# A change to a kernel

A Trainium2 kernel in raw Bass for eight cores. Each change is traced through the code before it is run; then its result is given, and at the end why.

## The inputs

From the reference program:

~~~python
kernel_name = 'mk_prb_d1_jaxref_1024_7e1069'
~~~

The reference program's inputs, by name, type and shape, before any split over the cores:

~~~text
L0_attn_x: float32 [32, 2048, 1024]
L0_attn_Wq: float32 [1024, 1024]
L0_attn_Wk: float32 [1024, 1024]
L0_attn_Wv: float32 [1024, 1024]
L0_attn_Wo: float32 [1024, 1024]
L0_attn_bo: float32 [1024]
L0_ffn_G1_R: float32 [1, 32, 4, 32]
L0_ffn_G2_R: float32 [4, 16, 1, 16]
L0_ffn_G1_I: float32 [1, 32, 4, 32]
L0_ffn_G2_I: float32 [4, 16, 1, 16]
L0_ffn_bias_real: float32 [512]
L0_ffn_bias_imag: float32 [512]
~~~

## The kernel

This version passes the check below. Parts that the changes do not touch are left out, as marked.

~~~python
import contextlib
import numpy as np
import ml_dtypes
import concourse.bass as bass
import concourse.mybir as mybir
from concourse.bass_utils import run_bass_kernel_spmd
F32 = mybir.dt.float32
BF16 = mybir.dt.bfloat16
AF = mybir.ActivationFunctionType
ALU = mybir.AluOpType
BF16NP = ml_dtypes.bfloat16
E = 1024
CH = 128
MC = 4
MAC = CH * MC
EPS = 1e-5
N_CORES = 8
NX = 4
NR = 3
FIRST_SLOT = -15
AHEAD = 8
def _consts():
    s = np.arange(128)[:, None]
    t = np.arange(128)[None, :]
    return {"c_const": np.concatenate([s <= t, s == t], axis=1).astype(BF16NP)}
def build(n_seq, L):
    nc = bass.Bass("TRN2", target_bir_lowering=False)
    CPS = L // CH
    NCH = n_seq * CPS
    NQ = 16 * (NCH // MC)
    x_d = nc.dram_tensor("x", [n_seq, L, E], F32, kind="ExternalInput").ap()
    y_d = nc.dram_tensor("y", [n_seq, L, E], F32, kind="ExternalOutput").ap()
    wk_d = nc.dram_tensor("wk", [8, 128, 8, 128], F32, kind="ExternalInput").ap()
    wq_d = nc.dram_tensor("wq", [8, 128, 8, 128], F32, kind="ExternalInput").ap()
    wv_d = nc.dram_tensor("wv", [2, 128, 8, 512], F32, kind="ExternalInput").ap()
    wo_d = nc.dram_tensor("wo", [2, 128, 8, 512], F32, kind="ExternalInput").ap()
    bo_d = nc.dram_tensor("bo", [E], F32, kind="ExternalInput").ap()
    bf_d = nc.dram_tensor("bf", [E], F32, kind="ExternalInput").ap()
    g1_d = nc.dram_tensor("g1", [128, 1024], F32, kind="ExternalInput").ap()
    g2_d = nc.dram_tensor("g2", [128, 128], F32, kind="ExternalInput").ap()
    const_d = nc.dram_tensor("c_const", [128, 256], BF16, kind="ExternalInput").ap()
    stack = contextlib.ExitStack()
    def sb(name, shape, dt):
        return stack.enter_context(nc.sbuf_tensor(name, shape, dt))
    def ps(name, shape, dt):
        return stack.enter_context(nc.psum_tensor(name, shape, dt))
    def sem(name):
        return stack.enter_context(nc.semaphore(name))
    with stack:
        wk = sb("wk_sb", [128, 8, 8, 128], BF16)
        wq = sb("wq_sb", [128, 8, 8, 128], BF16)
        wv = sb("wv_sb", [128, 2, 8, 512], BF16)
        wo = sb("wo_sb", [128, 2, 8, 512], BF16)
        mR = sb("mR", [128, 4, 512], BF16)
        mD = sb("mD", [128, 4, 512], BF16)
        mP = sb("mP", [128, 4, 512], BF16)
        xd = [sb(f"xd{i}", [128, 4, 128], BF16) for i in range(2)]
        xln = [sb(f"xln{i}", [128, E], F32) for i in range(NX)]
        res = [sb(f"res{i}", [128, E], F32) for i in range(NR)]
        bias = sb("bias", [128, E], F32)
        xn = [sb(f"xn{i}", [128, E], BF16) for i in range(2)]
        xfm = [sb(f"xfm{i}", [128, 8, MAC], BF16) for i in range(3)]
# ... lines 63 to 68 left out
        att = [sb(f"att{i}", [128, E], BF16) for i in range(2)]
# ... lines 70 to 81 left out
        G = [ps(f"G{i}", [128, 512], F32) for i in range(3)]
        K1 = ps("K1", [128, 512], F32)
        T = K1[:, :].bitcast(BF16)
        C = ps("C", [128, 1024], F32)
        S = ps("S", [128, 1024], F32)
        tabA = afm[:, :, :, :].rearrange("p q i t -> p (q i t)").bitcast(F32)
        tabB = xd[0][:, :, :].rearrange("p i t -> p (i t)").bitcast(F32)[:, 0:128]
        lent = xfm[2][:, :, :].rearrange("p i t -> p (i t)").bitcast(F32)
        prod, totR, totI, prod_v = lent[:, 0:512], lent[:, 512:1024], lent[:, 1024:1536], lent[:, 1536:2048]
        totI_v = [res[2][:, 0:512], res[2][:, 512:1024]]
        bf_tmp = res[1]
        l_const = sem("l_const")
        l_bias = sem("l_bias")
        l_tab = sem("l_tab")
        l_wk = [sem(f"l_wk{i}") for i in range(8)]
        l_wq = [sem(f"l_wq{i}") for i in range(4)]
        l_wv = [sem(f"l_wv{i}") for i in range(2)]
        l_wo = [sem(f"l_wo{i}") for i in range(2)]
        l_x = [sem(f"l_x{i}") for i in range(NX)]
# ... lines 101 to 105 left out
        p_xT, p_qk, p_v, p_sc = sem("p_xT"), sem("p_qk"), sem("p_v"), sem("p_sc")
        p_num, p_sd, p_out, p_k = sem("p_num"), sem("p_sd"), sem("p_out"), sem("p_k")
        d_set, d_bn, d_agg, d_nmr = sem("d_set"), sem("d_bn"), sem("d_agg"), sem("d_nmr")
        d_mat = sem("d_mat")
        d_min, d_phi, d_mask = sem("d_min"), sem("d_phi"), sem("d_mask")
        d_den, d_rec, d_att, d_k, d_fin = sem("d_den"), sem("d_rec"), sem("d_att"), sem("d_k"), sem("d_fin")
        a_ln, a_rstd, a_xn, a_exp = sem("a_ln"), sem("a_rstd"), sem("a_xn"), sem("a_exp")
        a_v, a_sh, a_warm, a_xfm = sem("a_v"), sem("a_sh"), sem("a_warm"), sem("a_xfm")
        g_bias, g_mul, g_sum, g_m, g_res = sem("g_bias"), sem("g_mul"), sem("g_sum"), sem("g_m"), sem("g_res")
        g_xd = sem("g_xd")
        slots = range(FIRST_SLOT, NCH + 1)
        def is_chunk(c):
            return 0 <= c < NCH
        def is_first(c):
            return c % CPS == 0
        def group0(s):
            return 4 * (s + 9) if s < -1 else 4 * (s + 5)
        def has_groups(s):
            return (-9 <= s < -1) or (s >= 3 and group0(s) < NQ)
        def last_bank(s):
            return G[0] if is_chunk(s - 1) else G[2]
        def stat_chunk(s):
            return s + 15 if s + 15 < AHEAD else s + 10 if s + 10 >= AHEAD else -1
        def norm_chunk(s):
            return s + 14 if s + 14 < AHEAD else s + 10 if s + 10 >= AHEAD else -1
        def heads66(t):
            return t[:, :].rearrange("p (h w) -> p h w", w=66)
        def sc_pos(h):
            return 8 * (h // 8) + 4 * (h % 2) + (h % 8) // 2
        def cols(c):
            return slice(CH * (c % MC), CH * (c % MC) + CH)
        def nth(c):
            return 16 * (c // 2 + 1)
        def nth_x(c):
            return nth(c - AHEAD)
        def rows(c):
            return c // CPS, slice((c % CPS) * CH, (c % CPS) * CH + CH)
        with nc.Block() as block:
            @block.gpsimd
            def _(gp):
                for i in range(2):
                    gp.dma_start(wk[:, i, :, :], wk_d[i]).then_inc(l_wk[i], 16)
                gp.wait_ge(l_tab, 2 * 16)
                for i in range(2, 8):
                    gp.dma_start(wk[:, i, :, :], wk_d[i]).then_inc(l_wk[i], 16)
                n_mul = n_sum = 0
                for p0 in range(4):
                    for i, total in enumerate((totR, totI) if p0 < 2 else (totR,)):
                        for c in range(4):
                            o = 512 * i + 128 * p0 + 32 * c
                            a = tabA[:, o:o + 32].rearrange("p (b o) -> p b o", o=1).broadcast_to((128, 32, 16))
                            o = 64 * i + 16 * c
                            b = tabB[:, o:o + 16].rearrange("p (o e) -> p o e", o=1).broadcast_to((128, 32, 16))
                            dst = total if c == 0 else prod
                            if n_sum > 0:
                                gp.wait_ge(g_sum, n_sum)
                            gp.tensor_tensor(dst.rearrange("p (b e) -> p b e", e=16), a, b, ALU.mult
                                             ).then_inc(g_mul, 1)
                            n_mul += 1
                            if c > 0:
                                gp.wait_ge(g_mul, n_mul)
                                gp.tensor_tensor(total, total, prod, ALU.add).then_inc(g_sum, 1)
                                n_sum += 1
                        if (p0, i) == (0, 0):
                            for q in range(4):
                                gp.dma_start(wq[:, 2 * q:2 * q + 2, :, :],
                                             wq_d[2 * q:2 * q + 2].rearrange("i p k f -> p i k f")).then_inc(l_wq[q], 16)
                        if (p0, i) == (0, 1):
                            for h in range(2):
                                gp.dma_start(wv[:, h, :, :], wv_d[h]).then_inc(l_wv[h], 16)
                        if (p0, i) == (1, 0):
                            for h in range(2):
                                gp.dma_start(wo[:, h, :, :], wo_d[h]).then_inc(l_wo[h], 16)
                    gp.wait_ge(g_sum, n_sum)
                    if p0 >= 2:
                        gp.wait_ge(d_mat, 7 * (p0 - 1))
                    im = totI if p0 < 2 else totI_v[p0 - 2]
                    gp.tensor_copy(mR[:, p0, :], totR).then_inc(g_m, 1)
                    gp.tensor_tensor(mD[:, p0, :], totR, im, ALU.subtract).then_inc(g_m, 1)
                    gp.tensor_tensor(mP[:, p0, :], totR, im, ALU.add).then_inc(g_m, 1)
                    gp.wait_ge(g_m, 3 * p0 + 3)
                    if p0 == 2:
                        gp.wait_ge(l_bias, 32)
                        gp.tensor_tensor(bias[:, :], bias[:, :], bf_tmp[:, :], ALU.add).then_inc(g_bias, 1)
                gp.wait_ge(g_bias, 1)
                for b in range(NCH):
                    if b < AHEAD:
                        gp.wait_ge(a_xfm, b + 1)
                    else:
                        gp.wait_ge(l_xT[b % 2], nth_x(b))
                    if b >= 2:
                        gp.wait_ge(p_k, b - 1)
                    f = xfm[(b // MC) % 3]
                    gp.tensor_tensor(xd[b % 2][:, :, :], f[:, 0:4, cols(b)], f[:, 4:8, cols(b)], ALU.subtract
                                     ).then_inc(g_xd, 1)
                    gp.wait_ge(l_r[b % NR], 16 * (b // NR + 1))
                    gp.tensor_tensor(res[b % NR][:, :], res[b % NR][:, :], bias[:, :], ALU.add).then_inc(g_res, 1)
            @block.sync
            def _(sp):
                def load_x(k):
                    q, r = rows(k)
                    sp.dma_start(xln[k % NX][:, :], x_d[q, r, :]).then_inc(l_x[k % NX], 16)
                def load_res(b):
                    q, r = rows(b)
                    sp.dma_start(res[b % NR][:, :], x_d[q, r, :]).then_inc(l_r[b % NR], 16)
                sp.dma_start(const[:, :], const_d).then_inc(l_const, 16)
                load_x(0)
                sp.dma_start(tabA, g1_d).then_inc(l_tab, 16)
                sp.dma_start(tabB, g2_d).then_inc(l_tab, 16)
                for k in range(1, NX):
                    load_x(k)
                for s in range(FIRST_SLOT, NCH + 2):
                    b = s - 1
                    if is_chunk(b):
                        sp.wait_ge(d_att, 2 * b + 2)
                        if b == 0:
                            sp.wait_ge(g_m, 12)
                        if b >= 2:
                            sp.wait_ge(p_out, 2 * (b - 2) + 2)
                        sp.dma_start_transpose(afm[:, b % 2, :, :], att[b % 2][:, :]).then_inc(l_aT[b % 2], 16)
                    c = s + 1
                    if is_chunk(c):
                        if c % MC == 0:
                            sp.wait_ge(d_phi, 16 * (c // MC) + 8)
                        if c >= 2:
                            sp.wait_ge(p_sd, c - 1)
                        sp.dma_start_transpose(pk[c % 2][:, :].rearrange("p (i f) -> p i f", f=128),
                                               phk[(c // MC) % 2][:, c % MC, :, :]).then_inc(l_kT[c % 2], 16)
                    k = s + 13
                    if 0 <= k < AHEAD:
                        sp.wait_ge(a_xn, k + 1)
                        load_x(k + NX)
                    k = s + 9
                    if k >= AHEAD and is_chunk(k):
                        sp.wait_ge(a_xn, k + 1)
                        if k == AHEAD:
                            sp.wait_ge(g_m, 12)
                        if k >= 12:
                            sp.wait_ge(p_out, 2 * (k - 12) + 2)
                            sp.wait_ge(g_xd, k - 11)
                        sp.dma_start_transpose(xfm[(k // MC) % 3][:, :, cols(k)], xn[k % 2][:, :]
                                               ).then_inc(l_xT[k % 2], 16)
                        if is_chunk(k + NX):
                            load_x(k + NX)
                    if s == -5:
                        sp.dma_start(bias[:, :], bo_d.rearrange("(o k) -> o k", o=1).broadcast_to((128, E))
                                     ).then_inc(l_bias, 16)
                        sp.dma_start(bf_tmp[:, :], bf_d.rearrange("(o k) -> o k", o=1).broadcast_to((128, E))
                                     ).then_inc(l_bias, 16)
                    if is_chunk(s - 2):
                        q, r = rows(s - 2)
                        sp.wait_ge(d_fin, 2 * (s - 2) + 2)
                        sp.dma_start(y_d[q, r, :], res[(s - 2) % NR][:, :]).then_inc(l_st[(s - 2) % NR], 16)
                    b = s
                    if is_chunk(b):
# ... lines 261 to 267 left out
                for i in range(NR):
                    sp.wait_ge(l_st[i], 16 * len(range(i, NCH, NR)))
            @block.tensor
            def _(pe):
                def project(n, bank):
                    m, g = n // 16, n % 16
                    w = (wk, wq)[g // 8]
                    i = g % 8
                    if g == 0 and m < 2:
                        pe.wait_ge(a_xfm, 4 * m + 4)
                    elif g == 0:
                        pe.wait_ge(l_xT[0], nth_x(4 * m + 2))
                        pe.wait_ge(l_xT[1], nth_x(4 * m + 3))
                    if m == 0:
                        if g < 8:
                            pe.wait_ge(l_wk[i], 16)
                        else:
                            pe.wait_ge(l_wq[i // 2], 16)
                    for kc in range(8):
                        mm = pe.matmul(bank[:, :], w[:, i, kc, :], xfm[m % 3][:, kc, :],
                                       start=(kc == 0), stop=(kc == 7))
                    mm.then_inc(p_qk, 1)
                def values(c, h, bank):
                    if c == 0:
                        pe.wait_ge(l_wv[h], 16)
                    for kc in range(8):
                        mm = pe.matmul(bank[:, :], xfm[(c // MC) % 3][:, kc, cols(c)], wv[:, h, kc, :],
                                       start=(kc == 0), stop=(kc == 7))
                    mm.then_inc(p_v, 1)
                def outputs(b, h, bank):
                    if b == 0:
                        pe.wait_ge(g_m, 12)
                        pe.wait_ge(l_wo[h], 16)
                    f, m = xfm[(b // MC) % 3], (mD, mP)[h]
                    for kc in range(4):
                        pe.matmul(bank[:, :], f[:, (4, 0)[h] + kc, cols(b)], m[:, kc, :], start=(kc == 0), stop=False)
                    if h == 0:
                        pe.wait_ge(l_aT[b % 2], nth(b))
                    for ic in range(8):
                        mm = pe.matmul(bank[:, :], afm[:, b % 2, ic, :], wo[:, h, ic, :], start=False, stop=(ic == 7))
                    mm.then_inc(p_out, 1)
                def shared_product(b):
                    pe.wait_ge(g_xd, b + 1)
                    if b == 0:
                        pe.wait_ge(g_m, 12)
                        pe.wait_ge(a_xfm, AHEAD)
                    else:
                        pe.wait_ge(d_k, 2 * (b - 1) + 2)
                    for kc in range(4):
                        mm = pe.matmul(K1[:, :], xd[b % 2][:, kc, :], mR[:, kc, :], start=(kc == 0), stop=(kc == 3))
                    mm.then_inc(p_k, 1)
                def scores(c, h):
                    a = (c // MC) % 2
                    for j in range(4):
                        for odd in (0, 1):
                            hd = 8 * h + 2 * j + odd
                            lo = 64 * odd
                            mm = pe.matmul(C[:, 512 * odd + 128 * j:512 * odd + 128 * j + 128],
                                           phk[a][lo:lo + 64, c % MC, hd // 2, :],
                                           phq[a][lo:lo + 64, hd // 2, cols(c)], start=True, stop=True)
                    mm.then_inc(p_sc, 1)
# ... lines 329 to 353 left out
                def transposes(k):
                    pe.wait_ge(a_xn, k + 1)
                    if k == 0:
                        pe.wait_ge(l_const, 16)
                    else:
                        pe.wait_ge(a_xfm, k)
                    for i in range(8):
                        t = pe.transpose(T[:, 128 * i:128 * i + 128], xn[k % 2][:, 128 * i:128 * i + 128], ident)
                    t.then_inc(p_xT, 1)
                for s in slots:
                    n = group0(s)
                    new, now, old = s + 1, s, s - 1
                    if has_groups(s):
                        if s == 3:
                            pe.wait_ge(a_v, 2 * (new - 1) + 2)
                        elif s > 3:
                            pe.wait_ge(d_phi, n)
                        elif n >= 4:
                            pe.wait_ge(d_phi, n - 3)
                        project(n, G[0])
                    if is_chunk(new):
# ... lines 375 to 383 left out
                        elif new >= 1:
                            pe.wait_ge(a_v, 2 * (new - 1) + 1)
                        else:
                            pe.wait_ge(d_phi, 4 * AHEAD - 1)
                        values(new, 0, G[1])
                    if has_groups(s):
                        if old >= 1:
                            pe.wait_ge(d_fin, 2 * (old - 1) + 1)
                        elif n >= 4:
                            pe.wait_ge(d_phi, n)
                        project(n + 1, G[2])
                    if is_chunk(new):
                        pe.wait_ge(d_mask, 2 * new + 1)
                        scores(new, 1)
                    if is_chunk(now):
                        pe.wait_ge(l_kT[now % 2], nth(now))
                        pe.wait_ge(a_v, 2 * now + 2)
                        if now > 0:
                            pe.wait_ge(a_sh, 2 * now)
                        state(now)
                    if is_chunk(new):
                        if has_groups(s):
                            pe.wait_ge(d_phi, n + 1)
                        elif new >= 1:
                            pe.wait_ge(a_v, 2 * (new - 1) + 2)
                        else:
                            pe.wait_ge(d_phi, 4 * AHEAD - 3)
                        values(new, 1, G[0])
                    if has_groups(s):
# ... lines 413 to 431 left out
                    if is_chunk(old):
                        if has_groups(s):
                            pe.wait_ge(d_phi, n + 2)
                        elif old >= 1:
                            pe.wait_ge(d_fin, 2 * (old - 1) + 1)
                        else:
                            pe.wait_ge(d_phi, 4 * AHEAD)
                        outputs(old, 0, G[2])
                    if has_groups(s):
                        if not is_chunk(old):
                            pe.wait_ge(d_phi, n + 2)
                        elif is_chunk(new):
                            pe.wait_ge(a_v, 2 * new + 2)
                        project(n + 3, last_bank(s))
                    if is_chunk(now):
                        pe.wait_ge(d_att, 2 * now + 1)
                        numerators(now, 1)
                    if is_chunk(old):
                        if has_groups(s):
                            pe.wait_ge(d_phi, n + 3)
                        elif is_chunk(new):
                            pe.wait_ge(a_v, 2 * new + 1)
                        elif old >= 1:
                            pe.wait_ge(d_fin, 2 * (old - 1) + 2)
                        outputs(old, 1, G[1])
                    if 0 <= s + 14 < AHEAD:
                        transposes(s + 14)
            @block.vector
            def _(dv):
                def stats(k):
                    if k >= 2:
                        dv.wait_ge(a_xn, k - 1)
                        dv.wait_ge(d_agg, k - 1)
                    dv.wait_ge(l_x[k % NX], 16 * (k // NX + 1))
                    x, t = xln[k % NX], st6[k % 2]
                    dv.bn_stats(t[:, 0:6], x[:, 0:512]).then_inc(d_bn, 1)
                    dv.bn_stats(t[:, 6:12], x[:, 512:1024]).then_inc(d_bn, 1)
                    dv.bn_aggr(mv[k % 2][:, 0:2], t[:, :])._wait_ge(d_bn, 2 * k + 2).then_inc(d_agg, 1)
                def mean_by_std(k):
                    i = k % 2
                    dv.scalar_tensor_tensor(nmr[i][:, 0:1], mv[i][:, 0:1], -1.0, rstd[i][:, 0:1],
                                            ALU.mult, ALU.mult)._wait_ge(a_rstd, k + 1).then_inc(d_nmr, 1)
                def phi(n, bank):
                    m, g = n // 16, n % 16
                    if g < 8:
                        dst = phk[m % 2][:, :, g, :]
                    else:
                        dst = phq[m % 2][:, g - 8, :].rearrange("p (j t) -> p j t", t=CH)
                    if m >= 2 and g == 0:
                        dv.wait_ge(p_sc, 8 * (m - 1))
                        dv.wait_ge(l_kT[0], nth(4 * (m - 1) - 2))
                        dv.wait_ge(l_kT[1], nth(4 * (m - 1) - 1))
                    if m >= 2 and g == 8:
                        dv.wait_ge(p_num, 8 * (m - 1))
                    e = esc[n % 4]
                    dv.tensor_scalar(e[:, :], e[:, :], 1.0, None, ALU.min)._wait_ge(a_exp, n + 1).then_inc(d_min, 1)
                    dv.scalar_tensor_tensor(dst, bank[:, :].rearrange("p (j t) -> p j t", t=CH), 0.0,
                                            e[:, :].rearrange("p (j t) -> p j t", t=CH), ALU.max, ALU.add
                                            )._wait_ge(d_min, n + 1).then_inc(d_phi, 1)
                def masked(c, h):
                    if c == 0 and h == 0:
                        dv.wait_ge(l_const, 16)
                    if c >= 2:
                        dv.wait_ge(p_num, 2 * (c - 2) + h + 1)
                    dv.tensor_tensor(
                        sc[c % 2][:, 1024 * h:1024 * h + 1024].rearrange("p (j t) -> p j t", t=128),
                        C[:, :].rearrange("p (j t) -> p j t", t=128),
                        mask.rearrange("p (o t) -> p o t", o=1).broadcast_to((128, 8, 128)),
                        ALU.mult)._wait_ge(p_sc, 2 * c + h + 1).then_inc(d_mask, 1)
                def quotient(c, h):
                    i = 2 * c + h
                    view = C[:, :].rearrange("p (k w) -> p k w", k=2)[:, :, 0:264].rearrange("p k (j w) -> p k j w", w=66)
                    if c >= 2 and h == 0:
                        dv.wait_ge(l_aT[c % 2], nth(c - 2))
                    if i > 0:
                        dv.wait_ge(d_att, i)
                    dv.tensor_scalar(den[:, :].rearrange("p (k j) -> p k j", k=2), view[:, :, :, 64],
                                     EPS, None, ALU.add)._wait_ge(p_num, i + 1).then_inc(d_den, 1)
                    dv.reciprocal(rec[:, :], den[:, :])._wait_ge(d_den, i + 1).then_inc(d_rec, 1)
                    dv.tensor_tensor(
                        att[c % 2][:, 512 * h:512 * h + 512].rearrange("p (k j w) -> p k j w", k=2, w=64),
                        view[:, :, :, 0:64],
                        rec[:, :].rearrange("p (k j o) -> p k j o", k=2, o=1).broadcast_to((128, 2, 4, 64)),
                        ALU.mult)._wait_ge(d_rec, i + 1).then_inc(d_att, 1)
                def finish(b, h, bank):
                    r = res[b % NR][:, 512 * h:512 * h + 512]
                    dv.wait_ge(d_k, 2 * b + h + 1)
                    dv.tensor_tensor(r, bank[:, :], r, ALU.add)._wait_ge(p_out, 2 * b + h + 1).then_inc(d_fin, 1)
                def finish_shared(b, h):
                    r = res[b % NR][:, 512 * h:512 * h + 512]
                    if h == 0:
                        dv.wait_ge(g_res, b + 1)
                    dv.tensor_tensor(r, r, K1[:, :], (ALU.add, ALU.subtract)[h])._wait_ge(p_k, b + 1).then_inc(d_k, 1)
                def matrix_step(j):
                    p0, i = 2 + j // 7, j % 7
                    total = totI_v[p0 - 2]
                    if j == 0:
                        dv.wait_ge(l_tab, 2 * 16)
                    else:
                        dv.wait_ge(d_mat, j)
                    if i == 0 or i % 2 == 1:
                        c = (i + 1) // 2
                        o = 512 + 128 * p0 + 32 * c
                        a = tabA[:, o:o + 32].rearrange("p (b o) -> p b o", o=1).broadcast_to((128, 32, 16))
                        o = 64 + 16 * c
                        b = tabB[:, o:o + 16].rearrange("p (o e) -> p o e", o=1).broadcast_to((128, 32, 16))
                        dst = total if c == 0 else prod_v
                        dv.tensor_tensor(dst.rearrange("p (b e) -> p b e", e=16), a, b, ALU.mult).then_inc(d_mat, 1)
                    else:
                        dv.tensor_tensor(total, total, prod_v, ALU.add).then_inc(d_mat, 1)
# ... lines 542 to 547 left out
                for s in slots:
                    n = group0(s)
                    new, now, old = s + 1, s, s - 1
                    if has_groups(s):
                        phi(n, G[0])
                    if is_chunk(new):
                        masked(new, 0)
                    if has_groups(s):
                        phi(n + 1, G[2])
                    if is_chunk(new):
                        masked(new, 1)
                    if is_chunk(stat_chunk(s)):
                        stats(stat_chunk(s))
                    if -9 <= s < -2:
                        matrix_step(2 * (s + 9))
                    if has_groups(s):
                        phi(n + 2, G[1])
                    if is_chunk(now):
                        quotient(now, 0)
                    if is_chunk(norm_chunk(s)):
                        mean_by_std(norm_chunk(s))
                    if -9 <= s < -2:
                        matrix_step(2 * (s + 9) + 1)
                    if is_chunk(old):
                        finish_shared(old, 0)
                        finish_shared(old, 1)
# ... lines 574 to 577 left out
                        quotient(now, 1)
                    if is_chunk(old):
                        finish(old, 1, G[1])
            @block.scalar
            def _(ac):
                def exps(n, bank):
                    if n >= 4:
                        ac.wait_ge(d_phi, n - 3)
                    ac.activation(esc[n % 4][:, :], bank[:, :], AF.Exp)._wait_ge(p_qk, n + 1).then_inc(a_exp, 1)
                def values_out(c, h, bank):
                    if c >= 2 and h == 0:
                        ac.wait_ge(p_num, 2 * (c - 2) + 2)
                        ac.wait_ge(p_sd, c - 1)
                    ac.copy(heads66(vt[c % 2])[:, 8 * h:8 * h + 8, 0:64],
                            bank[:, :].rearrange("p (h w) -> p h w", w=64)
                            )._wait_ge(p_v, 2 * c + h + 1).then_inc(a_v, 1)
                def shadow(c):
                    if c >= 1:
                        ac.wait_ge(p_num, 2 * (c - 1) + 2)
                    ac.wait_ge(p_sd, c + 1)
                    for odd in (0, 1):
                        lo = 64 * odd
                        dst = heads66(sbf[c % 2])[lo:lo + 64, odd::2, 0:65].rearrange("p (k q) w -> p k q w", k=2)
                        src = S[lo:lo + 64, :].rearrange("p (k w) -> p k w", k=2)[:, :, 0:260]
                        ac.copy(dst, src.rearrange("p k (q w) -> p k q w", w=65)).then_inc(a_sh, 1)
                def inv_std(k):
                    i = k % 2
                    if k >= 2:
                        ac.wait_ge(a_xn, k - 1)
                    ac.activation(lnv[i][:, :], mv[i][:, 1:2], AF.Ln, bias=epsc[:, 0:1], scale=1.0
                                  )._wait_ge(d_agg, k + 1).then_inc(a_ln, 1)
                    ac.activation(rstd[i][:, :], lnv[i][:, :], AF.Exp, bias=0.0, scale=-0.5
                                  )._wait_ge(a_ln, k + 1).then_inc(a_rstd, 1)
                def normalize(k):
                    i = k % 2
                    if k >= AHEAD + 2:
                        ac.wait_ge(l_xT[i], nth_x(k - 2))
                    elif k >= 2:
                        ac.wait_ge(p_xT, k - 1)
                    ac.activation(xn[i][:, :], xln[k % NX][:, :], AF.Identity, bias=nmr[i][:, 0:1],
                                  scale=rstd[i][:, 0:1])._wait_ge(d_nmr, k + 1).then_inc(a_xn, 1)
                def feature_major(k):
                    ac.copy(xfm[(k // MC) % 3][:, :, cols(k)], T.rearrange("p (i t) -> p i t", t=128)
                            )._wait_ge(p_xT, k + 1).then_inc(a_xfm, 1)
                ac.wait_ge(d_set, 7)
                ac.activation(lnv[1][:, :], epsc[:, :], AF.Ln).then_inc(a_warm, 1)
                ac.wait_ge(a_warm, 1)
                for s in slots:
                    n = group0(s)
                    new, now = s + 1, s
                    if has_groups(s):
                        exps(n, G[0])
                    if is_chunk(new):
                        values_out(new, 0, G[1])
# ... lines 632 to 634 left out
                        values_out(new, 1, G[0])
                    if has_groups(s):
                        exps(n + 2, G[1])
                    if is_chunk(stat_chunk(s)):
                        inv_std(stat_chunk(s))
                    if 0 <= s + 13 < AHEAD:
                        feature_major(s + 13)
                    if is_chunk(now):
                        shadow(now)
                    if is_chunk(norm_chunk(s)):
                        normalize(norm_chunk(s))
                    if has_groups(s):
                        exps(n + 3, last_bank(s))
    return nc
def kernel(**inputs):
    def arr(k):
        return np.asarray(inputs[k])
# ... lines 652 to 664 left out
    shared["g2"] = np.tile(np.concatenate(g2, axis=1), (8, 1))
    in_maps = []
    for core in range(N_CORES):
# ... lines 668 to 670 left out
    res = run_bass_kernel_spmd(nc, in_maps, core_ids=list(range(N_CORES)))
    out = np.concatenate([np.asarray(r["y"]) for r in res.results], axis=0)
    return out.astype(np.float32, copy=False)
~~~

## The check

Each version is built for the chip and then run in the instruction-level simulator with its race detector on. The run must end, and the outputs must be finite and agree with the reference within bounds. A version can fail by a data race, a semaphore race, a deadlock, NaN or inf, wrong values, a read of memory that it has not written, or a refusal by the build. The simulator fills memory that was never written with NaN and refuses most reads of bytes that still belong to an earlier tile.

## Change 1, to the kernel above

~~~diff
--- before.py
+++ after.py
@@ -17,7 +17,7 @@
 N_CORES = 8
 NX = 4
 NR = 3
-FIRST_SLOT = -15
+FIRST_SLOT = -13
 AHEAD = 8
 def _consts():
     s = np.arange(128)[:, None]
@@ -84,11 +84,13 @@
         T = K1[:, :].bitcast(BF16)
         C = ps("C", [128, 1024], F32)
         S = ps("S", [128, 1024], F32)
+        S0 = S[:, 0:512]
         tabA = afm[:, :, :, :].rearrange("p q i t -> p (q i t)").bitcast(F32)
         tabB = xd[0][:, :, :].rearrange("p i t -> p (i t)").bitcast(F32)[:, 0:128]
         lent = xfm[2][:, :, :].rearrange("p i t -> p (i t)").bitcast(F32)
         prod, totR, totI, prod_v = lent[:, 0:512], lent[:, 512:1024], lent[:, 1024:1536], lent[:, 1536:2048]
-        totI_v = [res[2][:, 0:512], res[2][:, 512:1024]]
+        real = [totR, totR, totI, att[0][:, :].bitcast(F32)]
+        imag = [totI, att[1][:, :].bitcast(F32), res[2][:, 0:512], res[2][:, 512:1024]]
         bf_tmp = res[1]
         l_const = sem("l_const")
         l_bias = sem("l_bias")
@@ -107,10 +109,10 @@
         p_num, p_sd, p_out, p_k = sem("p_num"), sem("p_sd"), sem("p_out"), sem("p_k")
         d_set, d_bn, d_agg, d_nmr = sem("d_set"), sem("d_bn"), sem("d_agg"), sem("d_nmr")
         d_mat = sem("d_mat")
-        d_min, d_phi, d_mask = sem("d_min"), sem("d_phi"), sem("d_mask")
+        d_min, d_phi, d_mask, d_xfm = sem("d_min"), sem("d_phi"), sem("d_mask"), sem("d_xfm")
         d_den, d_rec, d_att, d_k, d_fin = sem("d_den"), sem("d_rec"), sem("d_att"), sem("d_k"), sem("d_fin")
         a_ln, a_rstd, a_xn, a_exp = sem("a_ln"), sem("a_rstd"), sem("a_xn"), sem("a_exp")
-        a_v, a_sh, a_warm, a_xfm = sem("a_v"), sem("a_sh"), sem("a_warm"), sem("a_xfm")
+        a_v, a_sh, a_warm, a_relu = sem("a_v"), sem("a_sh"), sem("a_warm"), sem("a_relu")
         g_bias, g_mul, g_sum, g_m, g_res = sem("g_bias"), sem("g_mul"), sem("g_sum"), sem("g_m"), sem("g_res")
         g_xd = sem("g_xd")
         slots = range(FIRST_SLOT, NCH + 1)
@@ -123,11 +125,11 @@
         def has_groups(s):
             return (-9 <= s < -1) or (s >= 3 and group0(s) < NQ)
         def last_bank(s):
-            return G[0] if is_chunk(s - 1) else G[2]
-        def stat_chunk(s):
-            return s + 15 if s + 15 < AHEAD else s + 10 if s + 10 >= AHEAD else -1
-        def norm_chunk(s):
-            return s + 14 if s + 14 < AHEAD else s + 10 if s + 10 >= AHEAD else -1
+            return G[0] if is_chunk(s - 1) else S0
+        def first_chunk(s):
+            return s + 13 if s + 13 < AHEAD else -1
+        def late_chunk(s):
+            return s + 10 if s + 10 >= AHEAD else -1
         def heads66(t):
             return t[:, :].rearrange("p (h w) -> p h w", w=66)
         def sc_pos(h):
@@ -143,54 +145,50 @@
         with nc.Block() as block:
             @block.gpsimd
             def _(gp):
-                for i in range(2):
+                gp.wait_ge(l_x[3], 16)
+                for i in range(8):
                     gp.dma_start(wk[:, i, :, :], wk_d[i]).then_inc(l_wk[i], 16)
+                for q in range(4):
+                    gp.dma_start(wq[:, 2 * q:2 * q + 2, :, :],
+                                 wq_d[2 * q:2 * q + 2].rearrange("i p k f -> p i k f")).then_inc(l_wq[q], 16)
                 gp.wait_ge(l_tab, 2 * 16)
-                for i in range(2, 8):
-                    gp.dma_start(wk[:, i, :, :], wk_d[i]).then_inc(l_wk[i], 16)
-                n_mul = n_sum = 0
-                for p0 in range(4):
-                    for i, total in enumerate((totR, totI) if p0 < 2 else (totR,)):
-                        for c in range(4):
-                            o = 512 * i + 128 * p0 + 32 * c
-                            a = tabA[:, o:o + 32].rearrange("p (b o) -> p b o", o=1).broadcast_to((128, 32, 16))
-                            o = 64 * i + 16 * c
-                            b = tabB[:, o:o + 16].rearrange("p (o e) -> p o e", o=1).broadcast_to((128, 32, 16))
-                            dst = total if c == 0 else prod
-                            if n_sum > 0:
-                                gp.wait_ge(g_sum, n_sum)
-                            gp.tensor_tensor(dst.rearrange("p (b e) -> p b e", e=16), a, b, ALU.mult
-                                             ).then_inc(g_mul, 1)
-                            n_mul += 1
-                            if c > 0:
-                                gp.wait_ge(g_mul, n_mul)
-                                gp.tensor_tensor(total, total, prod, ALU.add).then_inc(g_sum, 1)
-                                n_sum += 1
-                        if (p0, i) == (0, 0):
-                            for q in range(4):
-                                gp.dma_start(wq[:, 2 * q:2 * q + 2, :, :],
-                                             wq_d[2 * q:2 * q + 2].rearrange("i p k f -> p i k f")).then_inc(l_wq[q], 16)
-                        if (p0, i) == (0, 1):
-                            for h in range(2):
-                                gp.dma_start(wv[:, h, :, :], wv_d[h]).then_inc(l_wv[h], 16)
-                        if (p0, i) == (1, 0):
-                            for h in range(2):
-                                gp.dma_start(wo[:, h, :, :], wo_d[h]).then_inc(l_wo[h], 16)
+                n_mul = n_sum = n_m = 0
+                blocks = [(0, 0), (0, 1), (1, 0), (2, 0), (3, 0)]
+                for p0, i in blocks:
+                    total = (real, imag)[i][p0]
+                    for c in range(4):
+                        o = 512 * i + 128 * p0 + 32 * c
+                        a = tabA[:, o:o + 32].rearrange("p (b o) -> p b o", o=1).broadcast_to((128, 32, 16))
+                        o = 64 * i + 16 * c
+                        b = tabB[:, o:o + 16].rearrange("p (o e) -> p o e", o=1).broadcast_to((128, 32, 16))
+                        dst = total if c == 0 else prod
+                        if n_sum > 0:
+                            gp.wait_ge(g_sum, n_sum)
+                        gp.tensor_tensor(dst.rearrange("p (b e) -> p b e", e=16), a, b, ALU.mult
+                                         ).then_inc(g_mul, 1)
+                        n_mul += 1
+                        if c > 0:
+                            gp.wait_ge(g_mul, n_mul)
+                            gp.tensor_tensor(total, total, prod, ALU.add).then_inc(g_sum, 1)
+                            n_sum += 1
+                    if (p0, i) == (0, 1):
+                        for h in range(2):
+                            gp.dma_start(wv[:, h, :, :], wv_d[h]).then_inc(l_wv[h], 16)
+                    if (p0, i) == (1, 0):
+                        for h in range(2):
+                            gp.dma_start(wo[:, h, :, :], wo_d[h]).then_inc(l_wo[h], 16)
                     gp.wait_ge(g_sum, n_sum)
-                    if p0 >= 2:
-                        gp.wait_ge(d_mat, 7 * (p0 - 1))
-                    im = totI if p0 < 2 else totI_v[p0 - 2]
-                    gp.tensor_copy(mR[:, p0, :], totR).then_inc(g_m, 1)
-                    gp.tensor_tensor(mD[:, p0, :], totR, im, ALU.subtract).then_inc(g_m, 1)
-                    gp.tensor_tensor(mP[:, p0, :], totR, im, ALU.add).then_inc(g_m, 1)
-                    gp.wait_ge(g_m, 3 * p0 + 3)
-                    if p0 == 2:
-                        gp.wait_ge(l_bias, 32)
-                        gp.tensor_tensor(bias[:, :], bias[:, :], bf_tmp[:, :], ALU.add).then_inc(g_bias, 1)
-                gp.wait_ge(g_bias, 1)
+                    for q in [0] if (p0, i) == (0, 1) else [1, 2, 3] if p0 == 3 else []:
+                        if q > 0:
+                            gp.wait_ge(d_mat, 7 * q)
+                        gp.tensor_copy(mR[:, q, :], real[q]).then_inc(g_m, 1)
+                        gp.tensor_tensor(mD[:, q, :], real[q], imag[q], ALU.subtract).then_inc(g_m, 1)
+                        gp.tensor_tensor(mP[:, q, :], real[q], imag[q], ALU.add).then_inc(g_m, 1)
+                        n_m += 3
+                        gp.wait_ge(g_m, n_m)
                 for b in range(NCH):
                     if b < AHEAD:
-                        gp.wait_ge(a_xfm, b + 1)
+                        gp.wait_ge(d_xfm, b + 1)
                     else:
                         gp.wait_ge(l_xT[b % 2], nth_x(b))
                     if b >= 2:
@@ -198,6 +196,10 @@
                     f = xfm[(b // MC) % 3]
                     gp.tensor_tensor(xd[b % 2][:, :, :], f[:, 0:4, cols(b)], f[:, 4:8, cols(b)], ALU.subtract
                                      ).then_inc(g_xd, 1)
+                    if b == 0:
+                        gp.wait_ge(l_bias, 32)
+                        gp.tensor_tensor(bias[:, :], bias[:, :], bf_tmp[:, :], ALU.add).then_inc(g_bias, 1)
+                        gp.wait_ge(g_bias, 1)
                     gp.wait_ge(l_r[b % NR], 16 * (b // NR + 1))
                     gp.tensor_tensor(res[b % NR][:, :], res[b % NR][:, :], bias[:, :], ALU.add).then_inc(g_res, 1)
             @block.sync
@@ -208,12 +210,12 @@
                 def load_res(b):
                     q, r = rows(b)
                     sp.dma_start(res[b % NR][:, :], x_d[q, r, :]).then_inc(l_r[b % NR], 16)
+                load_x(0)
                 sp.dma_start(const[:, :], const_d).then_inc(l_const, 16)
-                load_x(0)
+                for k in range(1, NX):
+                    load_x(k)
                 sp.dma_start(tabA, g1_d).then_inc(l_tab, 16)
                 sp.dma_start(tabB, g2_d).then_inc(l_tab, 16)
-                for k in range(1, NX):
-                    load_x(k)
                 for s in range(FIRST_SLOT, NCH + 2):
                     b = s - 1
                     if is_chunk(b):
@@ -231,9 +233,11 @@
                             sp.wait_ge(p_sd, c - 1)
                         sp.dma_start_transpose(pk[c % 2][:, :].rearrange("p (i f) -> p i f", f=128),
                                                phk[(c // MC) % 2][:, c % MC, :, :]).then_inc(l_kT[c % 2], 16)
-                    k = s + 13
+                    k = s + 13 if s < -9 else s + 9 if s >= -5 else -1
                     if 0 <= k < AHEAD:
                         sp.wait_ge(a_xn, k + 1)
+                        if k >= NX:
+                            sp.wait_ge(d_phi, 4 * k)
                         load_x(k + NX)
                     k = s + 9
                     if k >= AHEAD and is_chunk(k):
@@ -247,7 +251,7 @@
                                                ).then_inc(l_xT[k % 2], 16)
                         if is_chunk(k + NX):
                             load_x(k + NX)
-                    if s == -5:
+                    if s == -2:
                         sp.dma_start(bias[:, :], bo_d.rearrange("(o k) -> o k", o=1).broadcast_to((128, E))
                                      ).then_inc(l_bias, 16)
                         sp.dma_start(bf_tmp[:, :], bf_d.rearrange("(o k) -> o k", o=1).broadcast_to((128, E))
@@ -274,7 +278,7 @@
                     w = (wk, wq)[g // 8]
                     i = g % 8
                     if g == 0 and m < 2:
-                        pe.wait_ge(a_xfm, 4 * m + 4)
+                        pe.wait_ge(d_xfm, 4 * m + 4)
                     elif g == 0:
                         pe.wait_ge(l_xT[0], nth_x(4 * m + 2))
                         pe.wait_ge(l_xT[1], nth_x(4 * m + 3))
@@ -310,7 +314,7 @@
                     pe.wait_ge(g_xd, b + 1)
                     if b == 0:
                         pe.wait_ge(g_m, 12)
-                        pe.wait_ge(a_xfm, AHEAD)
+                        pe.wait_ge(d_xfm, AHEAD)
                     else:
                         pe.wait_ge(d_k, 2 * (b - 1) + 2)
                     for kc in range(4):
@@ -356,13 +360,15 @@
                     if k == 0:
                         pe.wait_ge(l_const, 16)
                     else:
-                        pe.wait_ge(a_xfm, k)
+                        pe.wait_ge(d_xfm, k)
                     for i in range(8):
                         t = pe.transpose(T[:, 128 * i:128 * i + 128], xn[k % 2][:, 128 * i:128 * i + 128], ident)
                     t.then_inc(p_xT, 1)
                 for s in slots:
                     n = group0(s)
                     new, now, old = s + 1, s, s - 1
+                    if 0 <= first_chunk(s) < 4:
+                        transposes(first_chunk(s))
                     if has_groups(s):
                         if s == 3:
                             pe.wait_ge(a_v, 2 * (new - 1) + 2)
@@ -390,8 +396,10 @@
                         if old >= 1:
                             pe.wait_ge(d_fin, 2 * (old - 1) + 1)
                         elif n >= 4:
-                            pe.wait_ge(d_phi, n)
+                            pe.wait_ge(d_phi, n - 2)
                         project(n + 1, G[2])
+                    if first_chunk(s) >= 4:
+                        transposes(first_chunk(s))
                     if is_chunk(new):
                         pe.wait_ge(d_mask, 2 * new + 1)
                         scores(new, 1)
@@ -400,6 +408,8 @@
                         pe.wait_ge(a_v, 2 * now + 2)
                         if now > 0:
                             pe.wait_ge(a_sh, 2 * now)
+                        else:
+                            pe.wait_ge(d_phi, 4 * AHEAD)
                         state(now)
                     if is_chunk(new):
                         if has_groups(s):
@@ -439,7 +449,8 @@
                         outputs(old, 0, G[2])
                     if has_groups(s):
                         if not is_chunk(old):
-                            pe.wait_ge(d_phi, n + 2)
+                            if n >= 4:
+                                pe.wait_ge(d_phi, n)
                         elif is_chunk(new):
                             pe.wait_ge(a_v, 2 * new + 2)
                         project(n + 3, last_bank(s))
@@ -454,8 +465,6 @@
                         elif old >= 1:
                             pe.wait_ge(d_fin, 2 * (old - 1) + 2)
                         outputs(old, 1, G[1])
-                    if 0 <= s + 14 < AHEAD:
-                        transposes(s + 14)
             @block.vector
             def _(dv):
                 def stats(k):
@@ -484,10 +493,16 @@
                     if m >= 2 and g == 8:
                         dv.wait_ge(p_num, 8 * (m - 1))
                     e = esc[n % 4]
-                    dv.tensor_scalar(e[:, :], e[:, :], 1.0, None, ALU.min)._wait_ge(a_exp, n + 1).then_inc(d_min, 1)
-                    dv.scalar_tensor_tensor(dst, bank[:, :].rearrange("p (j t) -> p j t", t=CH), 0.0,
-                                            e[:, :].rearrange("p (j t) -> p j t", t=CH), ALU.max, ALU.add
-                                            )._wait_ge(d_min, n + 1).then_inc(d_phi, 1)
+                    if m < 2:
+                        dv.scalar_tensor_tensor(dst, bank[:, :].rearrange("p (j t) -> p j t", t=CH), 1.0,
+                                                e[:, :].rearrange("p (j t) -> p j t", t=CH), ALU.add, ALU.min
+                                                )._wait_ge(a_relu, n + 1).then_inc(d_phi, 1)
+                    else:
+                        dv.tensor_scalar(e[:, :], e[:, :], 1.0, None, ALU.min
+                                         )._wait_ge(a_exp, n + 1).then_inc(d_min, 1)
+                        dv.scalar_tensor_tensor(dst, bank[:, :].rearrange("p (j t) -> p j t", t=CH), 0.0,
+                                                e[:, :].rearrange("p (j t) -> p j t", t=CH), ALU.max, ALU.add
+                                                )._wait_ge(d_min, n + 1 - 4 * AHEAD).then_inc(d_phi, 1)
                 def masked(c, h):
                     if c == 0 and h == 0:
                         dv.wait_ge(l_const, 16)
@@ -503,7 +518,9 @@
                     view = C[:, :].rearrange("p (k w) -> p k w", k=2)[:, :, 0:264].rearrange("p k (j w) -> p k j w", w=66)
                     if c >= 2 and h == 0:
                         dv.wait_ge(l_aT[c % 2], nth(c - 2))
-                    if i > 0:
+                    if i == 0:
+                        dv.wait_ge(g_m, 12)
+                    else:
                         dv.wait_ge(d_att, i)
                     dv.tensor_scalar(den[:, :].rearrange("p (k j) -> p k j", k=2), view[:, :, :, 64],
                                      EPS, None, ALU.add)._wait_ge(p_num, i + 1).then_inc(d_den, 1)
@@ -522,9 +539,12 @@
                     if h == 0:
                         dv.wait_ge(g_res, b + 1)
                     dv.tensor_tensor(r, r, K1[:, :], (ALU.add, ALU.subtract)[h])._wait_ge(p_k, b + 1).then_inc(d_k, 1)
+                def feature_major(k):
+                    dv.tensor_copy(xfm[(k // MC) % 3][:, :, cols(k)], T.rearrange("p (i t) -> p i t", t=128)
+                                   )._wait_ge(p_xT, k + 1).then_inc(d_xfm, 1)
                 def matrix_step(j):
-                    p0, i = 2 + j // 7, j % 7
-                    total = totI_v[p0 - 2]
+                    p0, i = 1 + j // 7, j % 7
+                    total = imag[p0]
                     if j == 0:
                         dv.wait_ge(l_tab, 2 * 16)
                     else:
@@ -548,6 +568,13 @@
                 for s in slots:
                     n = group0(s)
                     new, now, old = s + 1, s, s - 1
+                    k = first_chunk(s)
+                    if 0 <= k <= 4:
+                        stats(k)
+                    if 0 <= k:
+                        mean_by_std(k)
+                    if 1 <= k <= 4:
+                        feature_major(k - 1)
                     if has_groups(s):
                         phi(n, G[0])
                     if is_chunk(new):
@@ -556,18 +583,26 @@
                         phi(n + 1, G[2])
                     if is_chunk(new):
                         masked(new, 1)
-                    if is_chunk(stat_chunk(s)):
-                        stats(stat_chunk(s))
-                    if -9 <= s < -2:
-                        matrix_step(2 * (s + 9))
+                    if is_chunk(late_chunk(s)):
+                        stats(late_chunk(s))
+                    if 4 <= k:
+                        feature_major(k)
+                    if -9 <= s < -5:
+                        matrix_step(s + 9)
+                    if -5 <= s < -1:
+                        matrix_step(4 * (s + 6))
+                        matrix_step(4 * (s + 6) + 1)
                     if has_groups(s):
                         phi(n + 2, G[1])
                     if is_chunk(now):
                         quotient(now, 0)
-                    if is_chunk(norm_chunk(s)):
-                        mean_by_std(norm_chunk(s))
-                    if -9 <= s < -2:
-                        matrix_step(2 * (s + 9) + 1)
+                    if is_chunk(late_chunk(s)):
+                        mean_by_std(late_chunk(s))
+                    if -5 <= s < -1:
+                        matrix_step(4 * (s + 6) + 2)
+                        matrix_step(4 * (s + 6) + 3)
+                    if s == -2:
+                        matrix_step(20)
                     if is_chunk(old):
                         finish_shared(old, 0)
                         finish_shared(old, 1)
@@ -578,12 +613,16 @@
                         quotient(now, 1)
                     if is_chunk(old):
                         finish(old, 1, G[1])
+                    if 4 <= k < AHEAD - 1:
+                        stats(k + 1)
             @block.scalar
             def _(ac):
                 def exps(n, bank):
                     if n >= 4:
                         ac.wait_ge(d_phi, n - 3)
                     ac.activation(esc[n % 4][:, :], bank[:, :], AF.Exp)._wait_ge(p_qk, n + 1).then_inc(a_exp, 1)
+                    if n < 4 * AHEAD:
+                        ac.activation(bank[:, :], bank[:, :], AF.Relu)._wait_ge(a_exp, n + 1).then_inc(a_relu, 1)
                 def values_out(c, h, bank):
                     if c >= 2 and h == 0:
                         ac.wait_ge(p_num, 2 * (c - 2) + 2)
@@ -616,15 +655,15 @@
                         ac.wait_ge(p_xT, k - 1)
                     ac.activation(xn[i][:, :], xln[k % NX][:, :], AF.Identity, bias=nmr[i][:, 0:1],
                                   scale=rstd[i][:, 0:1])._wait_ge(d_nmr, k + 1).then_inc(a_xn, 1)
-                def feature_major(k):
-                    ac.copy(xfm[(k // MC) % 3][:, :, cols(k)], T.rearrange("p (i t) -> p i t", t=128)
-                            )._wait_ge(p_xT, k + 1).then_inc(a_xfm, 1)
                 ac.wait_ge(d_set, 7)
                 ac.activation(lnv[1][:, :], epsc[:, :], AF.Ln).then_inc(a_warm, 1)
                 ac.wait_ge(a_warm, 1)
                 for s in slots:
                     n = group0(s)
                     new, now = s + 1, s
+                    if first_chunk(s) >= 0:
+                        inv_std(first_chunk(s))
+                        normalize(first_chunk(s))
                     if has_groups(s):
                         exps(n, G[0])
                     if is_chunk(new):
@@ -635,14 +674,12 @@
                         values_out(new, 1, G[0])
                     if has_groups(s):
                         exps(n + 2, G[1])
-                    if is_chunk(stat_chunk(s)):
-                        inv_std(stat_chunk(s))
-                    if 0 <= s + 13 < AHEAD:
-                        feature_major(s + 13)
+                    if is_chunk(late_chunk(s)):
+                        inv_std(late_chunk(s))
                     if is_chunk(now):
                         shadow(now)
-                    if is_chunk(norm_chunk(s)):
-                        normalize(norm_chunk(s))
+                    if is_chunk(late_chunk(s)):
+                        normalize(late_chunk(s))
                     if has_groups(s):
                         exps(n + 3, last_bank(s))
     return nc
~~~

### Trace

1. Hunks in order.
- FIRST_SLOT goes from -15 to -13.
- S0 names the first bank of S. `real`/`imag` replace `totI_v` and borrow att[0], att[1], res[2].
- Semaphores: d_xfm and a_relu are new, a_xfm goes.
- `last_bank` returns S0 instead of G[2] early. first_chunk and late_chunk replace the two chunk maps.
- GpSimd: weight DMAs sit behind l_x[3], the matrix blocks are reordered, the bias add moves after xd(0).
- SP: load order, the load_x(8..11) slots, and the bias loads at s=-2.
- PE: d_xfm waits, transposes moved, G2/S0 waits, a wait before state(0).
- DVE: one-op phi for m<2, feature_major, matrix steps 0..20, quotient(0) waits on g_m.
- ACT: Relu in place in the bank, and the feature_major copy leaves.

2. Is the new phi the same function? ACT does Exp from the bank into esc, then `ac.activation(bank[:, :], bank[:, :], AF.Relu)._wait_ge(a_exp, n + 1)`. DVE then forms min(relu(x)+1, exp x). For x>0, exp x >= x+1, so x+1 results; for x<0 it is min(1, exp x) = exp x. That equals max(x,0)+min(exp x,1). Bank and esc are one PSUM and one SBUF input, and the Relu output to PSUM is fp32, a 4-byte dtype, which the Trainium skill's PSUM page requires of a ScalarE write. The value holds.

3. Counts. `n < 4 * AHEAD` is n<32, which is m<2. a_relu reaches n+1 for group n. The first d_min increment comes from n=32, whose wait is 32+1-32=1. The Relu waits on its own Exp, and DVE waits on the Relu, so no two engines are in the bank. esc[n%4] is rewritten only after `ac.wait_ge(d_phi, n - 3)`, meaning phi(n-4) has read it.

4. Are the early banks free when PE rewrites them? Slot s=-8, n=4:
- G0: last held group 0; wait d_phi 1 covers phi(0).
- G2: last held group 1; the wait is n-2=2. The old value n was needed because group n-1 also used G2; it now uses S0.
- S0: last held group 3; the wait is n=4.
- G1: group n+2's wait is in left-out lines, and its use of G1 is unchanged.

At n=28 the waits are 25, 26 and 28, the same pattern. Later, values(0,0,G1) waits 31 (group 30), values(0,1,G0) waits 29 (group 28), outputs(0,0,G2) waits 32. All cover the last reader.

5. Does state(0) meet old S0 data? `pe.wait_ge(d_phi, 4 * AHEAD)` orders it after phi(31), the last S0 reader. The matmul flags of state are left out. If it relied on a zeroed S without a start flag, group 31's values would remain. The printed `is_first` exists for a restart per sequence, but no printed line shows the flag. The point stays as a residual doubt.

6. Does the first-chunk chain run? s=-13, k=0: DVE stats(0), then mean_by_std(0) waits a_rstd 1; ACT inv_std(0) needs d_agg 1, then normalize(0). PE transposes(0) needs a_xn 1 and l_const. s=-12: stats(1), mean_by_std(1), feature_major(0) on p_xT 1; PE transposes(1) waits d_xfm 1. No cycle.

s=-9, k=4: stats(4) needs l_x[0]=32, and SP issued load_x(4) at s=-13 after a_xn 1. Then mean_by_std(4), feature_major(3), which gives d_xfm 4 and opens project(0). PE does project(0), project(1), transposes(4); DVE does phi(0), phi(1), feature_major(4) on p_xT 5. PE's transposes(4) needs a_xn 5, and ACT normalizes 4 before exps(0). It closes.

s=-8, k=5: stats(5) was done at the end of s=-9; ACT inv_std(5) follows exps(3), and DVE mean_by_std(5) follows phi(3). s=-6: feature_major(7) gives d_xfm 8, so project(16) at s=-5 can go.

7. Scratch rows st6, mv, nmr, xn: stats(k) waits a_xn k-1 and d_agg k-1, so chunk k-2 is finished. normalize(k) waits p_xT k-1 up to k=9, so transposes(k-2) has read xn. T is rewritten only after d_xfm k. shared_product(0), which rewrites K1, waits d_xfm 8. Each reuse has its wait.

8. x loads: s=-13..-10 issue chunks 4..7. s=-5..-2 give k=4..7 and load 8..11 after a_xn k+1 and d_phi 16..28. stats(8) runs at s=-2, and load_x(8) needed only d_phi 16; stats(11) is at s=1, load_x(11) at s=-2 with d_phi 28. From k=8 the transpose branch loads chunk 12 on. No chunk is lost or doubled. GpSimd's `gp.wait_ge(l_x[3], 16)` is met by load_x(3); load_x(7) starts only after a_xn 4, which needs that load.

9. Matrix building. DVE j: -9..-6 give 0..3; s=-5 gives 4..7; s=-2 gives 16..19, then 20. That is 21 steps over p0=1..3, and d_mat ends at 21. The highest tabA column for p0=3, c=3 is 512+384+96+32=1024, the table's width. att bitcast to F32 is 512 columns, the size needed.

GpSimd: block (0,0) fills totR and (0,1) fills totI, and q=0 is consumed with g_m 3 before (1,0) overwrites totR and (2,0) overwrites totI. real[3] goes to att[0]. After (3,0), q=1,2,3 wait d_mat 7, 14, 21; g_m ends at 12.

10. Are the borrowed buffers free again in time?
- att[0]/att[1]: first other writer is quotient(0,0), which now does `dv.wait_ge(g_m, 12)`; later quotients follow on d_att.
- tabB is xd[0]: GpSimd writes it after d_mat 21 and its own g_sum and g_m waits.
- tabA is afm: SP waits g_m 12 at b=0.
- lent is xfm[2]: SP waits g_m 12 at k=8, slot -1, so res[2] loads at s=2 are also behind it.

GpSimd reaches g_m 12 without needing anything of slot 0, so quotient's wait makes no cycle.

11. Does the later bias add race the load of res[1], which is bf_tmp? The bias loads start at s=-2. GpSimd adds after xd(0) and increments g_bias, then waits `gp.wait_ge(g_bias, 1)` before using bias. load_res(1) is issued at s=1; its preceding waits are in the left-out lines. g_m 12 alone no longer implies the add, so a g_bias wait must be among them. Nothing printed shows a failure. The add needs only d_xfm 1 and l_bias 32, both met before slot 1, so such a wait could not deadlock.

12. Weights: wk and wq are now queued before l_tab; PE waits l_wk[i], l_wq[i//2] per group, unchanged. wv and wo stay behind their own waits. Printed readers of a_xfm were all changed to d_xfm.

13. Weighing: no printed line yields a fault. The riskiest new access is group n+3 in S0, closed by d_phi n between groups and `pe.wait_ge(d_phi, 4 * AHEAD)` before state(0). The left-out state flags and the load_res waits are the remaining doubts. The forecast is a pass.

Verdict before the run: it passes the check (chance of passing: 84 in 100).

### Result

The version passed the check. It also gave the right result on a Trainium2 chip.

## Why change 1 passed

A near version failed with a data race:

~~~text
RaceCondition: Single-core race (core 0)
WRITE(xln0) without proper synchronization with prior op READ(xln0) which is DVE instruction #27, but this WRITE is only synchronized with DVE instructions through #25. The current op is SDMA packets on HWDGE queue of SP (qSPDynamicHW) engines 0,1,2,3,4,5,6,7,8,9,10,11,12,13,14,15 (#11 on engine 0).
Prior Instruction I-11258 : DVE BNStats out=[dt.float32@st6_0_set:[[12, 128], [1, 6]]] in=[dt.float32@xln0_set:[[1024, 128], [1, 512]]]  update:S[d_bn]++1
[cut]
~~~

From that version to this one:

~~~diff
--- before.py
+++ after.py
@@ -234,5 +234,5 @@
                         sp.dma_start_transpose(pk[c % 2][:, :].rearrange("p (i f) -> p i f", f=128),
                                                phk[(c // MC) % 2][:, c % MC, :, :]).then_inc(l_kT[c % 2], 16)
-                    k = s + 13 if s < -9 else s + 9
+                    k = s + 13 if s < -9 else s + 9 if s >= -5 else -1
                     if 0 <= k < AHEAD:
                         sp.wait_ge(a_xn, k + 1)
~~~

The fragile place is the SP loop's load index: `k = s + 13 if s < -9 else s + 9 if s >= -5 else -1`. Slots -13 to -10 give k=0..3 and issue `load_x(k + NX)` for chunks 4..7. Slots -9 to -6 give -1 and load nothing. Slots -5 to -2 give k=4..7 and load chunks 8..11 behind `sp.wait_ge(a_xn, k + 1)` and `sp.wait_ge(d_phi, 4 * k)`.

Without the final `else -1`, slots -9 to -6 again give k=0..3. Slot -9 then repeats load_x(4) into xln0. Its own wait, a_xn 1, is long met, and SP has waited only for a_xn 4 by then. DVE's stats(4), released by l_x[0] at 32 from the first load, may still be reading xln0.

The message fits: a WRITE(xln0) from the SP queue against a BNStats reading xln0 into st6_0, which is chunk 4. Counted from 0, SP's transfers before it are the seven at the start and four loads, so #11 is the repeated load_x(4).

The rule, from the message: a DMA may overwrite a buffer only once it is ordered after the last read. Here a_xn 5 would order load_x(8), and no wait covers a repeated load_x(4).

The trace in hindsight. Step 8 decided the risk the near run exposes: chunks 4..7 at slots -13 to -10, chunks 8..11 at -5 to -2, "No chunk is lost or doubled". The recount agrees, with d_phi waits 16, 20, 24, 28.

Step 11 is false in "The add needs only d_xfm 1 and l_bias 32": in Pool's queue it also follows `gp.wait_ge(d_mat, 7 * q)` up to 21 and g_m 12. The conclusion survives.

Step 5 left the flags in `state` open, and steps 10 and 11 placed the `load_res` loads from left-out lines. The pass settles these for the simulator, and the stated right result on a chip agrees. The last step named S0 as riskiest; no run shows a fault there.

To carry over. When a change splits a loop's slot-to-chunk map into ranges, list the index for every slot, the gap between ranges included, and check that each buffer load is issued once and waits for the last reader of that buffer.
